# A change to a kernel

A Trainium2 kernel in raw Bass. Each change is traced through the code before it is run; then its result is given, and at the end why.

## The inputs

From the reference program:

~~~python
kernel_name = 'mk_xattn_ffn_d1_seqx_r2_444e0b'
~~~

The reference program's inputs, by name, type and shape:

~~~text
x: float32 [4, 2048, 512]
ctx_512: float32 [4, 77, 256]
L0_xattn_Wq: float32 [512, 512]
L0_xattn_bq: float32 [512]
L0_xattn_Wk: float32 [256, 512]
L0_xattn_bk: float32 [512]
L0_xattn_Wv: float32 [256, 512]
L0_xattn_bv: float32 [512]
L0_xattn_Wo: float32 [512, 512]
L0_xattn_bo: float32 [512]
L0_ffn_gate_w: float32 [8, 512]
L0_ffn_expert_w: float32 [8, 512, 512]
~~~

## The kernel

This version passes the check below. Parts that the changes do not touch are left out, as marked.

~~~python
import math
from contextlib import ExitStack
import concourse.bass as bass
from concourse import mybir
F32, F32R, F16, BF16, I32 = (mybir.dt.float32, mybir.dt.float32r, mybir.dt.float16,
                             mybir.dt.bfloat16, mybir.dt.int32)
ALU = mybir.AluOpType
ACT = mybir.ActivationFunctionType
X = mybir.AxisListType.X
P = 128
B, LQ, DM = 4, 2048, 512
LK, DC = 77, 256
H = 16
DK = DM // H
E = 8
EPS = 1e-5
KT = DM // P
CT = DC // P
HG = P // DK
TPC = 4
CH = TPC * P
NCHUNK = B * LQ // CH
CPB = NCHUNK // B
P_DVE = 2
KR = 3 * DK + 1
VR = 96
VC = DK + 1
NTOK = B * LQ
REGION = NTOK + P
ROW = DM + 3
C_RSTD, C_NMR, C_ID = DM, DM + 1, DM + 2
NTILE = NTOK // P + E
UNROLL = 8
NAHEAD = 2
SCALE = 1.0 / float(DK) ** 0.5
TOP = 16384.0
TOP_QK = 2048.0
ROW_ONE = 16384.0
ZEROS_MADE = 4
def order(text):
    names = [(w.rstrip("0123456789"), w) for w in text.split()]
    return [(kind, *(int(d) for d in w[len(kind):])) for kind, w in names]
STEPS = order("""
    T0 T1 NM C0 T2 C1 T3 O0 C2 S00 S01 Q0 S02 S03 O1 S10 M00 C3 S11 M01 Q1 S12 PV0 S13 M02 GC M03 M10 S20 S21 M11 M12
    O2 M13 S22 S23 Q2 R S30 S31 PV1 M20 Q3 S32 M21 S33 M22 PV2 M23 O3 M30 GX PV3 M31 M32 M33
""")
VECTOR = order("""
    T0 T1 NM C0 T2 C1 K T3 O0 B0 P00 P01 C2 Q0 O1 M00 B1 L0 C3 M01 L1 P10 P11 L2 Q1 M02 GC M03 L3 M10 M11 H P20 LE P21
    M12 V00 V01 O2 M13 B2 Q2 R V10 V11 M20 SL P30 Q3 V20 M21 M22 M23 V21 P31 O3 M30 B3 GX VE V30 M31 M32 M33 V31
""")
SCALAR = order("""
    T0 T1 C0 T2 C1 T3 S00 S01 C2 Q0 S02 S03 C3 S10 S11 Q1 S12 S13 EX0 S20 S21 S22 S23 Q2 X0 S30 S31 Q3 S32 X1 X2 S33 X3
""")
GPSIMD = order("""
    A0 A1 A2 P02 P03 A3 P12 P13 F P22 P23 P32 P33 G D
""")
STEPS_FIRST = order("""
    CX0 CX1 K0 K1 K2 K3 T0 AT T1 T2 AB CG DV0 T3 DV1 Q0 BT M00 M01 Q1 M02 DV2 M03 M10 M11 BB Q2 Q3 M12 M13 M20 DV3 M21
# ... lines 59 to 71 stand in the diff
""")
STEPS_ZERO = order("""
    GY NM DW0 T0 T1 T2 T3 S00 S01 DW1 DW2 S02 DW3 S03 Q0 S10 S11 M00 PV0 M01 S12 M02 Q1 S13 S20 DT M03 S21 M10 PV1 S22
    M11 M12 S23 Q2 M13 DG S30 S31 Q3 M20 M21 DB S32 M22 S33 M23 PV2 M30 DK M31 GX M32 M33 PV3
""")
VECTOR_ZERO = order("""
    GY NM DV2 DW0 DV3 T0 T1 WO0 T2 T3 P00 P01 DW1 DW2 CV L0 DW3 Q0 WO1 M00 P10 L1 V00 M01 M02 Q1 P11 V01 L2 P20 DT M03
    M10 P21 M11 V10 L3 M12 WO2 LE Q2 M13 DG P30 P31 Q3 M20 M21 V11 WO3 DB M22 M23 V20 M30 DK V21 M31 GX M32 M33 V30
    V31 GB
""")
SCALAR_ZERO = order("""
    DV3 WO1 T0 T1 T2 T3 S00 S01 S02 S03 Q0 S10 WO2 S11 S12 Q1 S13 S20 S21 S22 WO3 S23 Q2 S30 DG S31 Q3 EX2 X0 S32 S33
    X1 X2 EX3 X3
""")
GPSIMD_ZERO = order("""
    P02 P03 P12 P13 P22 F P23 P32 P33 TR A0 A1 A2 A3
""")
STEPS_LAST = order("""
    NM C0 C1 C2 C3 O0 S00 S01 O1 S02 GC S03 S10 O2 R S11 S12 O3 S13 E00 E01 PV0 S20 S21 S22 E02 S23 PV1 E03 S30 E10
    E11 S31 S32 S33 PV2 PV3
""")
VECTOR_LAST = order("""
    NM C0 C1 C2 C3 O0 B0 O1 P00 GC H P01 P10 O2 B1 R B2 O3 P11 V00 E00 SL E01 P20 V01 E02 P21 B3 V10 E03 VE P30 P31
    V11 V20 V21 E10 V30 V31 E11
""")
SCALAR_LAST = order("""
    C0 C1 C2 C3 S00 S01 S02 S03 S10 S11 S12 S13 E00 E01 S20 S21 E02 S22 S23 E03 S30 S31 S32 S33 E10 E11
""")
STEPS_END = order("""
    E12 C0 C1 C2 C3 E13 E20 E21 GC O0 R E22 E23 O1 E30 E31 O2 E32 O3 E33 E40 E41 E42 E43 E50 TT E51 E52 E53 E60 E61
    E62 E63 E70 E71 E72 E73
""")
VECTOR_END = order("""
    E12 C0 C1 C2 C3 E13 E20 E21 GC H O0 R PD TA E22 E23 B0 O1 E30 B1 VF0 E31 SL O2 E32 O3 B2 B3 E33 VF1 E40 E41 E42
    E43 E50 TT E51 E52 E53 E60 E61 E62 E63 E70 E71 E72 E73
""")
SCALAR_END = order("""
    E12 C0 C1 C2 C3 E13 E20 E21 E22 E23 E30 E31 E32 E33 E40 E41 E42 E43 E50 E51 E52 E53 E60 E61 E62 E63 E70 E71 E72
    E73
""")
FRONT, CORE, TAIL = {"T", "Q", "M", "GX"}, {"NM", "S", "PV", "P", "V", "K", "A"}, {"C", "O", "GC", "R", "B", "H", "VE", "SL", "G", "D"}
NEXT = {"X", "L", "LE", "F"}
SUMS = {"EX"}
BANKED = {"T", "C", "NM", "Q", "M", "O", "GX", "GC", "R", "E", "DW", "DT", "DG", "DB", "DK", "GY", "TT"}
SPLIT = {"T", "C", "Q", "E", "DG"}
WB, SB = 4, 2
LOADED = CPB * (B - 1)
def steps_of(front, core, tail, new=False, table=STEPS, sums=False):
    return [s for s in table if (s[0] in FRONT and front) or (s[0] in CORE and core) or (s[0] in TAIL and tail)
            or (s[0] in NEXT and new) or (s[0] in SUMS and sums)]
assert VECTOR.index(("GC",)) < VECTOR.index(("GX",))
assert STEPS[-1] == ("M", KT - 1, TPC - 1)
for _pe, _dve, _act in ((STEPS, VECTOR, SCALAR), (STEPS_FIRST, VECTOR_FIRST, SCALAR_FIRST),
                        (STEPS_ZERO, VECTOR_ZERO, SCALAR_ZERO), (STEPS_LAST, VECTOR_LAST, SCALAR_LAST), (STEPS_END, VECTOR_END, SCALAR_END)):
    for _kinds, _table in ((BANKED, _dve), (SPLIT, _act)):
        assert [s for s in _pe if s[0] in _kinds] == [s for s in _table if s[0] in _kinds]
STARTS = {id(STEPS): (STEPS_FIRST, STEPS_ZERO), id(VECTOR): (VECTOR_FIRST, VECTOR_ZERO),
          id(SCALAR): (SCALAR_FIRST, SCALAR_ZERO), id(GPSIMD): (GPSIMD_FIRST, GPSIMD_ZERO)}
ENDINGS = {id(STEPS): (STEPS_LAST, STEPS_END), id(VECTOR): (VECTOR_LAST, VECTOR_END),
           id(SCALAR): (SCALAR_LAST, SCALAR_END)}
class Chunk:
    def __init__(self, b, c):
        self.b, self.c = b, c
    def plus(self, k):
        return Chunk(self.b, self.c + k)
    @property
    def static(self):
        return isinstance(self.b, int)
    @property
# ... lines 141 to 160 left out
    def number(self, what, kinds):
        own = [s for s in self.steps() if s[0] in kinds]
        first, second, full = (len([s for s in t if s[0] in kinds])
# ... lines 164 to 167 left out
        if self.is_(0):
            return first + k
        if self.is_(NCHUNK):
            before = len([s for s in STEPS_LAST if s[0] in kinds])
            return first + second + full * (NCHUNK - 2) + before + k
        return (self.n - 1) * full + (first + second + k)
def build(nc, x, ctx, Wq, bq, Wk, bk, Wv, bv, Wo, bo, gate_w, expert_w, out):
# ... lines 175 to 178 left out
    def sem(name):
        if name not in sems:
            sems[name] = es.enter_context(nc.semaphore(name))
        return sems[name]
# ... lines 183 to 247 left out
    place = {"q_st": 0, "spare": 16384, "pp": 32768, "pf": 49152, "cc": 57344, "cT": 65536, "nmT": 73728, "xt3": 75776,
# ... lines 249 to 281 left out
    def load_keys(eng, b, dst, name, parts=range(3)):
        for part in parts:
            half = part // 2
            for j in range(HG):
                src = k_nat[half][j * DK:(j + 1) * DK, :, bass.ds(b, 1), :].rearrange("p g a s -> p (g a) s")
                eng.dma_start(dst[part * DK:(part + 1) * DK, j:H:HG, :], src).then_inc(sem(name), 16)
    def build_k(tt, b):
        for j in range(HG):
            src = k_nat[0][j * DK:(j + 1) * DK, :, bass.ds(b, 1), :].rearrange("p g a s -> p (g a) s")
            ins = tt.tensor_copy(k_cur[j * DK:(j + 1) * DK, :, j * LK:(j + 1) * LK], src)
        ins.then_inc(sem("k_built"), 1)
    def stack_k(tt, b):
        wait_alone(tt, "keys_in", 16 * 3 * HG * b)
        tt.tensor_copy(k_now[0:3 * DK, :, :], k_next[0:3 * DK, :, :]).then_inc(sem("stack_built"), 1)
    def copy_v(b):
        for dst, src in zip(v_now, v_all):
            ins = nc.vector.tensor_copy(dst[:], src[:, bass.ds(b, 1), :, :].rearrange("p a h k -> p (a h) k"))
        ins.then_inc(sem("v_built"), 1)
    row = at("row", [P, UNROLL, ROW], F32, "cc")
    tab = at("tab", [P, 2, NTILE], I32, "q_st", 16384 - 576)
    def first_row(sp, t):
        return sp.value_load(tab[0:1, 0, bass.ds(t, 1)], min_val=0, max_val=E * REGION)
    def load_rows(sp, first, u):
        sp.dma_start(row[:, u, :], rows[bass.ds(first, P), :]).then_inc(sem(f"row_in{u}"), 16)
    with ExitStack() as st:
        q_st = at("q_st", [P, H, CH], F16, "q_st")
        nmT = at("nmT", [H, CH], F16, "nmT")
        pf = at("pf", [LK, HG, CH], F32, "pf")
        pp = [at(f"p_{s}", [VR, 2, HG, CH], F16, "pp", n * 8192) for n, s in enumerate(("hi", "lo"))]
        cc = at("cc", [P, TPC, DM], F32, "cc")
        cT = [at(f"cT_{s}", [P, KT, CH], F16, "cT", n * 4096) for n, s in enumerate(("hi", "lo"))]
        used_up = [0]
        def late(name, shape, dt=F32):
            size = 4 * math.prod(shape[1:])
            used_up[0] += -(-size // 32) * 32
            assert used_up[0] <= 16384 - 576
            return at(name, shape, dt, "q_st", used_up[0] - -(-size // 32) * 32)
        zrow = late("zrow", [P, ROW])
        row_p = late("row_p", [P, 1])
        region = late("region", [P, E])
        ntf = late("ntf", [P, E])
        nti = late("nti", [P, E], I32)
        sums = [late(f"sums{n}", [P, 4 + E]) for n in range(4)]
        jump = late("jump", [P, E])
        start = late("start", [P, 1])
        pair = late("pair", [P, 2, E])
        cols = late("cols", [P, 2])
        pads = late("pads", [P, E], I32)
        sbank = [st.enter_context(nc.psum_tensor(f"scoresT{c}", [P, 512], F32)) for c in range(SB)]
        obank = [st.enter_context(nc.psum_tensor(f"pv{c}", [P, 512], F32)) for c in range(2)]
        wbank = [st.enter_context(nc.psum_tensor(f"work{c}", [P, 512], F32)) for c in range(WB)]
        blk = st.enter_context(nc.Block())
        def spare(name, shape, dt, where):
            return at(name, shape, dt, "spare", where)
        raw_q = at("raw_q", [P, KT, DM], F32, "cc")
        raw_o = at("raw_o", [P, KT, DM], F32, "xt3")
        woT = at("woT", [P, KT, DM], F32, "cT")
        cx = at("cx", [LK, B, DC], F32, "pf")
        raw_k = at("raw_k", [P, CT, DM], F32, "pf", 4096)
        kf = at("kf", [P, KT, B, LK], F32, "q_st")
        raw_v = spare("raw_v", [P, CT, DM], F32, 0)
        cxT = spare("cxT", [P, CT, B, LK], F32, 4096)
        bmat = spare("bmat", [P, 2, KT, P], F32, 6592)
        wgT = spare("wgT", [E, DM], F32, 10688)
        gT = spare("gT", [P, KT, E], F32, 12736)
        wgf = spare("wgf", [P, KT, E], F32, 12864)
        g8 = spare("g8", [E, DM], F32, 12992)
        onesf = spare("onesf", [P, P], F32, 15040)
        gmean = spare("gmean", [E, 1], F32, 15552)
        bvec = spare("bvec", [P, 4, KT], F32, 15584)
# ... lines 352 to 358 stand in the diff
        diag_a = spare("diag_a", [2, 2], BF16, 15840)
        diag_b = spare("diag_b", [4, 4], BF16, 15872)
        bound = spare("bound", [P, 6], F32, 15904)
        zero = spare("zero", [P, 1], F32, 15936)
        ebuf = [slot_at(f"ebuf_{n}", [P, 2, DM], F32, 5 + n, SLOT // 2) for n in range(2)]
        scale_bank = sbank[1]
        v_bank = [obank[1], obank[0], sbank[0], sbank[1]]
        v_order = [0, 1, 2, 3]
        pieces = expert_w.rearrange("e (t p) h -> (e t) p h", p=P)
        def sum_number(i, k):
            return k if i.before_loop else i.n + 3
        def sum_par(i, k):
            return k % 2 if i.before_loop else (i.slot + 1) % 2
        def piece(p):
            return pieces[bass.ds(2 * p, 2), :, :].rearrange("a p h -> p a h")
        full = steps_of(True, True, True)
        assert len([st_ for st_ in full if st_[0] in BANKED]) % WB == 0
        def use(i, *what):
            return i.number(what, BANKED)
        def bank_of(i, *what):
            return wbank[i.number(what, BANKED) % WB]
        def iterations(eng, iteration):
            iteration(Chunk(0, -1))
            iteration(Chunk(0, 0))
            for n in range(1, NCHUNK + 1):
                iteration(Chunk((n - 1) // CPB, (n - 1) % CPB + 1))
        def has_ln(i):
            return i.n + 2 < NCHUNK
        class OwnCount:
            def __init__(self, per):
                self.per, self.before, self.done, self.base = per, 0, 0, 0
            def begin(self, i):
                self.before += self.done
                self.base = self.before
                self.done = 0
            def value(self):
                return self.base + self.done
        def p_lo(tt, eng, i, g, j):
            wait_alone(eng, "exp_done", H * i.n + g * HG + j + 1 + SB)
            return tt.tensor_tensor(pp[1][0:LK, g % 2, j, :], pf[:, j, :], pp[0][0:LK, g % 2, j, :], ALU.subtract)
        @blk.sync
        def _(sp):
            def load(dst, src, name):
                sp.dma_start(dst, src).then_inc(sem(name), 16)
            def prologue():
                load(cx[:], ctx.rearrange("b s d -> s b d"), "ld_cx")
                load(raw_k[:], Wk.rearrange("(t p) n -> p t n", p=P), "ld_wk")
                for t in range(TPC):
                    load(xt[0][:, t, :], x[0, t * P:(t + 1) * P, :], "x_in0" if t == TPC - 1 else f"x_first{t}")
                for k in range(KT):
                    load(raw_q[:, k, :], Wq[k * P:(k + 1) * P, :], f"ld_wq{k}")
                load(raw_v[:], Wv.rearrange("(t p) n -> p t n", p=P), "ld_wv")
                load(raw_o[:], Wo.rearrange("(t p) n -> p t n", p=P), "ld_wo")
                load(xt[1][:], xv[1], "x_in1")
                load(bo_rep[:], bo.rearrange("(a n) -> a n", a=1).to_broadcast([P, DM]), "ld_bo_rep")
                with nc.allow_non_contiguous_dma(reason="two bias vectors by feature"):
                    load(bvec[:, BV, :], bv.rearrange("(t p) -> p t", p=P), "ld_bias")
                    load(bvec[:, BO, :], bo.rearrange("(t p) -> p t", p=P), "ld_bias")
                load(xt[2][:], xv[2], "x_in2")
                for k in range(2):
                    load(ebuf[k][:], piece(k), f"e_pre{k}")
                load(er_pre[:], expert_w[E - 1].rearrange("(t p) h -> p t h", p=P), f"e_in{E - 1}")
            def stack_queries(i, g):
                if i.is_(-1) and g >= 2:
                    return
                if g % 2 and not i.is_(-1):
                    wait_alone(sp, "scores_ready", H * i.n + (g + 1) * HG)
                if g % 2 or i.n < 1 or i.n > LOADED:
                    sp.wait_ge(sem("work_used"), use(i, "Q", g) + 1)
                if g % 2:
                    stack_pair(g // 2)
            def stack_pair(pair):
                for part, half in ((0, 0), (1, 1), (2, 0)):
                    for j in range(HG):
                        sp.dma_start(
                            q_st[part * DK:(part + 1) * DK, 2 * pair * HG + j:2 * (pair + 1) * HG:HG, :],
# ... lines 435 to 488 left out
        def _(pool):
# ... lines 490 to 608 left out
            for half in range(2):
                two = slice(2 * half, 2 * half + 2)
# ... lines 611 to 621 left out
        def _(pe):
# ... lines 623 to 627 left out
            def value_heads(b):
                if b == 0:
                    pe.wait_ge(sem("ld_wv"), 16)
                if b == 1:
                    pe.wait_ge(sem("gT_ready"), 1)
# ... lines 633 to 636 left out
            def context(k):
# ... lines 638 to 648 left out
                ins.then_inc(sem("g_filled"), 1)
            def keys(g):
# ... lines 651 to 656 left out
            def scale_step(kind):
# ... lines 658 to 665 left out
                if kind == "BT":
                    pe.wait_ge(sem("mb_ready"), 1)
                    pe.wait_ge(sem("scale_a"), 1)
                    nc.tensor.transpose(scale_bank[0:4, 0:P], mb[:], ident[:]).then_inc(sem("b_turned"), 1)
# ... lines 670 to 673 left out
            first = {"CX": context, "CG": gate, "K": keys, "DV": value_heads}
            def product(dst, a, bm, first=True, final=True):
                for n, (ia, ib) in enumerate(HL):
                    ins = nc.tensor.matmul(dst, a[ia], bm[ib], start=first and n == 0, stop=final and n == 2)
# ... lines 678 to 716 left out
            def banked(i, kind, *at):
# ... lines 718 to 769 left out
                if kind == "DW":
                    k, = at
                    for f in range(KT):
                        ins = nc.tensor.transpose(ps[:, f * P:(f + 1) * P], raw_o[:, f, k * P:(k + 1) * P], ident[:])
                    return ins
                if kind == "DT":
                    used(i, "DW", KT - 1)
                    return sum_of(ps[0:E, :], [(gT[:, k, :], woT[:, k, :]) for k in range(KT)])
# ... lines 778 to 782 left out
                if kind == "DB":
                    pe.wait_ge(sem("bmat_ready"), 1)
                    return sum_of(ps[:, :], [(bmat[:, 1, k, :], raw_o[:, k, :]) for k in range(KT)])
# ... lines 786 to 795 left out
                    return ins
                if kind == "TT":
                    pe.wait_ge(sem("columns_ready"), 1)
                    for n in range(2):
                        ins = nc.tensor.transpose(ps[0:1, n * P:(n + 1) * P], cols[:, n:n + 1], ident[:])
                    return ins
                pe.wait_ge(sem("one_hot"), i.n)
                for t in range(TPC):
                    for s_ in range(t + 1):
                        nc.tensor.matmul(ps[:, t * E:(t + 1) * E], tri[:] if s_ == t else ones[:], oh[:, s_, :],
                                         start=s_ == 0, stop=s_ == t)
                for s_ in range(TPC):
                    ins = nc.tensor.matmul(ps[:, TPC * E:(TPC + 1) * E], ones[:], oh[:, s_, :],
                                           start=s_ == 0, stop=s_ == TPC - 1)
                if i.is_(NCHUNK - 3):
                    pe.wait_ge(sem("e_maxed"), 1)
                    ins = nc.tensor.transpose(ps[0:1, P:2 * P], mx_e[:], ident[:])
                if i.is_(NCHUNK - 2):
                    pe.wait_ge(sem("e_max"), 1)
                    ins = nc.tensor.matmul(ps[:, P:P + 1], ones[0:1, :], mx_2[:], start=True, stop=True)
                return ins
            def iteration(i):
                for kind, *at in i.steps():
                    if kind == "S":
                        scores(i, *at)
                    elif kind == "PV":
                        values(i, *at)
                    elif kind in first:
                        first[kind](*at)
                    elif kind in ("AT", "AB", "BT", "BB"):
                        scale_step(kind)
                    else:
                        banked(i, kind, *at).then_inc(sem("work_filled"), 1)
            iterations(pe, iteration)
        @blk.scalar
        def _(act):
            def prologue():
                with nc.allow_non_contiguous_dma(reason="two bias vectors by feature"):
                    act.dma_start(bvec[:, BK, :], bk.rearrange("(t p) -> p t", p=P)).then_inc(sem("ld_bk"), 16)
                    act.dma_start(bvec[:, BQ, :], bq.rearrange("(t p) -> p t", p=P)).then_inc(sem("ld_bq"), 16)
                act.dma_start(g8[:], gate_w).then_inc(sem("ld_gate"), 16)
            def clear(n):
                act.wait_ge(sem("zero_ready"), 1)
                flat = pp[n][:].rearrange("p a j s -> p (a j s)").bitcast(F32)
                nc.scalar.activation(flat, zero[0:VR, :].to_broadcast([VR, HG * CH]), ACT.Copy)
            def context():
                act.wait_ge(sem("cx_filled"), 1)
                nc.scalar.activation(cxT[:, 0, :, :], sbank[0][:, 0:B * LK].rearrange("p (b s) -> p b s", b=B), ACT.Copy)\
                    .then_inc(sem("cxT0"), 1)
            def keys(g):
                if g == 0:
                    act.wait_ge(sem("ld_bk"), 16)
                act.wait_ge(sem("k_filled"), g + 1)
                nc.scalar.activation(kf[:, g, :, :], wbank[g][:, 0:B * LK].rearrange("p (b s) -> p b s", b=B),
                                     ACT.Identity, bias=bvec[:, BK, g:g + 1]).then_inc(sem("k_drained"), 1)
            def first_rows(t):
                normalised_x(Chunk(0, 0), t)
            def scaled(dst, src, col):
                return nc.scalar.activation(dst, src, ACT.Identity, scale=scl[0:src.shape[0], col:col + 1])
            def query_weight(g):
                act.wait_ge(sem("scale_a"), 1)
                scaled(wq[0][:, :, g * P:(g + 1) * P], raw_q[:, :, g * P:(g + 1) * P], S_WQ).then_inc(sem("wq_hi"), 1)
            def key_hi():
                act.wait_ge(sem("scale_a"), 1)
                act.wait_ge(sem("k_nat_clear"), 1)
                scaled(k_nat[0][:, :, 0:B, :], kf[:], S_K).then_inc(sem("k_hi"), 1)
            def value_hi(b):
                act.wait_ge(sem("scale_b"), 1)
                act.wait_ge(sem("v_clear"), 1)
# ... lines 865 to 870 stand in the diff
            def bias_columns():
                act.wait_ge(sem("ld_bias"), 2 * 16)
                nc.scalar.activation(bmat[:], bvec[:, BO:BV + 1, :].unsqueeze(3).to_broadcast([P, 2, KT, P]),
                                     ACT.Copy).then_inc(sem("bmat_ready"), 1)
            act.nop().then_inc(sem("exp_done"), SB)
            def normalised_x(n, t):
                if t == 0:
                    act.wait_ge(sem("factors_ready"), n.n + 1)
                nc.scalar.activation(xn[:, t, :], xt[n.slot][:, t, :], ACT.Identity, scale=rstd[:, t:t + 1],
                                     bias=nmr[:, t:t + 1]).then_inc(sem("xn_ready"), 1)
            def sum_piece(i, k):
                par = sum_par(i, k)
                src = ebuf[par][:]
                if i.before_loop and k >= 2:
                    act.wait_ge(sem(f"e_in{E - 1}"), 16)
                    src = er_pre[:, 2 * par:2 * par + 2, :]
                else:
                    loads = 1 if i.before_loop else i.b * (CPB // 2) + (i.c + 1) // 2 + 1
                    act.wait_ge(sem(f"e_pre{par}"), 16 * loads)
                if not i.before_loop or k >= 2:
# ... lines 891 to 897 stand in the diff
                        first[kind](*at)
                    elif kind == "EX":
                        sum_piece(i, *at)
                    elif kind == "X":
                        act.wait_ge(sem("work_filled"), use(i, "T", *at) + 1)
                        normalised_x(i.plus(2), *at)
                    elif kind in SPLIT:
                        act.wait_ge(sem("work_filled"), use(i, kind, *at) + 1)
                        ps = bank_of(i, kind, *at)
                        if kind == "E":
                            e, k = at
                            if (e, k) == (0, 0):
                                act.wait_ge(sem("e_scale"), 1)
                                act.wait_ge(sem("work_used"), use(Chunk(B - 1, CPB - 1), "O", TPC - 1) + 1)
                            ins = nc.scalar.activation(e_w[:, e, 0, k, :], ps[:, :], ACT.Identity,
                                                       scale=scl[:, S_E:S_E + 1])
                        elif kind == "DG":
                            flat = ps[:, 0:KT * E]
                            nc.scalar.activation(wgf[:].rearrange("p k e -> p (k e)"), flat, ACT.Copy)
                            ins = scaled(wg[0][:].rearrange("p k e -> p (k e)"), flat, S_WG)
                        elif kind == "Q":
                            ins = nc.scalar.activation(q[0][:, at[0], :], ps[:, :], ACT.Identity,
                                                       bias=bq_s[:, at[0]:at[0] + 1])
                        else:
                            dst = (xnT if kind == "T" else cT)[0][:, :, at[0] * P:(at[0] + 1) * P]
                            ins = nc.scalar.activation(dst, ps[:, :].rearrange("p (k n) -> p k n", k=KT), ACT.Copy)
                        ins.then_inc(sem("hi_ready"), 1)
                    elif kind == "S":
                        g, j = at
                        G = KT * i.n + g
                        if j == 0:
                            act.wait_ge(sem("values_ready"), 2 * G + 2)
                        if j < P_DVE:
                            act.wait_ge(sem("p_lo_ready"), P_DVE * (G - 1) + j + 1 + HG)
                        else:
                            act.wait_ge(sem("p_lo_pool"), (HG - P_DVE) * (G - 1) + j - P_DVE + 1 + HG)
                        n = g * HG + j
                        act.wait_ge(sem("scores_ready"), H * i.n + n + 1)
                        nc.scalar.activation(pf[:, j, :], sbank[n % SB][0:LK, :], ACT.Exp, scale=exp_scale[0:LK, :])
                        nc.scalar.activation(pp[0][0:LK, g % 2, j, :], sbank[n % SB][0:LK, :], ACT.Exp,
                                             scale=exp_scale[0:LK, :]).then_inc(sem("exp_done"), 1)
            prologue()
            iterations(act, iteration)
        @blk.vector
        def _(dve):
            own = OwnCount(21)
            def mark(ins):
                own.done += 1
                ins.then_inc(sem("dve_step"), 1)
            def do(ins):
                mark(ins)
                dve.wait_ge(sem("dve_step"), own.value())
            dve.nop().then_inc(sem("stack_built"), 1)
            dve.nop().then_inc(sem("normalised"), 2)
            dve.nop().then_inc(sem("values_ready"), 4)
            dve.nop().then_inc(sem("pay_stats"), 1)
            dve.nop().then_inc(sem("p_lo_ready"), HG)
            dve.nop().then_inc(sem("p_lo_pool"), HG)
            def ln_stats(n, t):
                if t == 0:
                    dve.wait_ge(sem(f"x_in{n.slot}"), 16 * (n.batch + 1))
                ins = nc.vector.bn_stats(bst[:, t, :], xt[n.slot][:, t, :])
                if t == TPC - 1:
                    mark(ins)
            def ln_end(n):
                wait_alone(dve, "dve_step", own.value())
                if not n.is_(0):
                    wait_alone(dve, "std_ready", n.n)
                for t in range(TPC):
# ... lines 967 to 1002 left out
            def banked(i, kind, *at):
                dve.wait_ge(sem("work_filled"), use(i, kind, *at) + 1)
                ps = bank_of(i, kind, *at)
                if kind == "M":
                    g, t = at
                    return nc.vector.tensor_reduce(negmax[:, t, g * HG:(g + 1) * HG],
                                                   ps[:, 0:HG * LK].rearrange("p (j s) -> p j s", j=HG), X, ALU.max,
# ... lines 1010 to 1012 left out
                if kind == "DW":
                    return nc.vector.tensor_copy(woT[:, at[0], :], ps[:, :])
# ... lines 1015 to 1055 left out
            def expert_max(ps):
                once(nc.vector.tensor_reduce(mx_1[:], ps[0:1, P:2 * P], X, ALU.max))
# ... lines 1058 to 1061 left out
            def expert_scale(ps):
                c = slice(S_E, S_E + 1)
# ... lines 1064 to 1075 left out
            def one_hot(i):
                if i.is_(NCHUNK - 3):
                    dve.wait_ge(sem("e_summed"), 2 * E)
                    nc.vector.tensor_reduce(mx_e[:], e_sum[:], X, ALU.max).then_inc(sem("e_maxed"), 1)
                dve.wait_ge(sem("work_used"), use(i, "GC") + 1)
                do(nc.vector.tensor_reduce(lmax[:], lg[:], X, ALU.max))
                do(nc.vector.tensor_tensor(lg[:], lg[:], lmax[:].unsqueeze(2).to_broadcast([P, TPC, E]), ALU.is_ge))
                do(nc.vector.tensor_tensor(lg[:], lg[:], weight8[:].unsqueeze(1).to_broadcast([P, TPC, E]), ALU.mult))
                do(nc.vector.tensor_reduce(lmax[:], lg[:], X, ALU.max))
# ... lines 1085 to 1091 left out
            def ln2_half(i, half):
# ... lines 1093 to 1095 left out
                two = slice(2 * half, 2 * half + 2)
# ... lines 1097 to 1107 left out
            def slots(i):
# ... lines 1109 to 1111 left out
                do(nc.vector.tensor_reduce(slotf[:], lg[:], X, ALU.add))
# ... lines 1113 to 1115 left out
            XY = mybir.AxisListType.XY
            early = steps(dve, "dve_prep")
            def absmax(dst, src, axis=XY):
                return nc.vector.tensor_reduce(dst, src, axis, ALU.max, apply_absolute_value=True)
            def clear(half):
# ... lines 1121 to 1124 left out
            def clear_small():
                nc.vector.memset(zero[:], 0.0).then_inc(sem("zero_ready"), 1)
                early(nc.vector.memset(mb[:], 0.0))
# ... lines 1128 to 1134 left out
            def context():
                dve.wait_ge(sem("cx_filled"), 2)
                nc.vector.tensor_copy(cxT[:, 1, :, :], sbank[1][:, 0:B * LK].rearrange("p (b s) -> p b s", b=B))\
                    .then_inc(sem("cxT1"), 1)
            def gate_mean():
                dve.wait_ge(sem("ld_gate"), 16)
                early(nc.vector.tensor_reduce(gmean[:], g8[:], X, ALU.add))
                early(nc.vector.tensor_scalar(gmean[:], gmean[:], 1.0 / DM, None, ALU.mult))
                nc.vector.tensor_scalar(g8[:], g8[:], gmean[:, 0:1], None, ALU.subtract).then_inc(sem("gate_centred"), 1)
            def gate_copy():
                dve.wait_ge(sem("g_filled"), 1)
                nc.vector.tensor_copy(gT[:].rearrange("p k e -> p (k e)"), obank[0][:, 0:KT * E])\
                    .then_inc(sem("gT_ready"), 1)
            def context_max():
                dve.wait_ge(sem("ld_cx"), 16)
                absmax(mb[0:LK, 0:1], cx[:])
            def bias_max():
                dve.wait_ge(sem("ld_bq"), 16)
                early(absmax(mq[:, KT:KT + 1], bvec[:, BQ, :], X))
                nc.vector.tensor_scalar(mq[:, KT:KT + 1], mq[:, KT:KT + 1], 1.0 / DM, None, ALU.mult)\
                    .then_inc(sem("mq_ready"), 1)
            def first_stats(t):
                dve.wait_ge(sem("x_in0" if t == TPC - 1 else f"x_first{t}"), 16)
                ins = nc.vector.bn_stats(bst[:, t, :], xt[0][:, t, :])
                if t == TPC - 1:
                    early(ins)
            def first_stats_end():
                for t in range(TPC):
                    ins = nc.vector.bn_aggr(mv[:, t, :], bst[:, t, :])
                early(ins)
                nc.vector.tensor_scalar(ve[:], mv[:, :, 1], EPS, None, ALU.add).then_inc(sem("ln_stats"), 1)
            def query_max(k):
                dve.wait_ge(sem(f"ld_wq{k}"), 16)
                absmax(mq[:, k:k + 1], raw_q[:, k, :], X).then_inc(sem("mq_ready"), 1)
            def key_max():
                dve.wait_ge(sem("k_drained"), KT)
                absmax(ma[:, 0:1], kf[:].rearrange("p g b s -> p (g b s)"), X).then_inc(sem("ma_ready"), 1)
            def a_maxima():
                dve.wait_ge(sem("mq_ready"), KT + 1)
                nc.vector.tensor_reduce(ma[:, 1:2], mq[:], X, ALU.max).then_inc(sem("ma_ready"), 1)
            def reduced(top, ps, diag, name):
                early(nc.vector.tensor_reduce(top[:], ps, X, ALU.max))
                n = top.shape[0]
                nc.vector.tensor_scalar(diag[:], ident[0:n, 0:n], top[:], None, ALU.mult).then_inc(sem(name), 1)
            def powers(c, src):
                early(nc.vector.tensor_scalar(bound[:, c], src, 1e-25, None, ALU.max))
                early(nc.vector.tensor_scalar(inv[:, c].bitcast(I32), bound[:, c].bitcast(I32), 0x7F800000, None,
                                              ALU.bitwise_and))
            def a_reduced():
                dve.wait_ge(sem("a_turned"), 1)
                reduced(top_a, scale_bank[0:2, 0:P], diag_a, "diag_a")
            def a_scales():
                dve.wait_ge(sem("a_spread"), 1)
                c = slice(S_K, S_WQ + 1)
                powers(c, scale_bank[:, P:P + 2])
                nc.vector.tensor_scalar(inv[:, S_K:S_K + 1], inv[:, S_K:S_K + 1], 1.0 / TOP_QK, None, ALU.mult)
                early(nc.vector.tensor_scalar(inv[:, S_WQ:S_WQ + 1], inv[:, S_WQ:S_WQ + 1], 2.0 * DM / TOP_QK, None,
                                              ALU.mult))
                early(nc.vector.reciprocal(scl[:, c], inv[:, c]))
                nc.vector.tensor_scalar(bq_s[:], bvec[:, BQ, :], scl[:, S_WQ:S_WQ + 1], None, ALU.mult)
                nc.vector.scalar_tensor_tensor(out=exp_scale[:], in0=inv[:, S_WQ:S_WQ + 1], scalar=SCALE,
                                               in1=inv[:, S_K:S_K + 1], op0=ALU.mult, op1=ALU.mult)\
                    .then_inc(sem("scale_a"), 1)
            def query_weight(g):
                dve.wait_ge(sem("wq_hi"), g + 1)
                cols = slice(g * P, (g + 1) * P)
                low(wq[1][:, :, cols], raw_q[:, :, cols], scl[:, S_WQ:S_WQ + 1], wq[0][:, :, cols])\
                    .then_inc(sem("wq_lo"), 1)
            def key_lo():
                dve.wait_ge(sem("k_hi"), 1)
# ... lines 1205 to 1220 stand in the diff
                reduced(top_b, scale_bank[0:4, 0:P], diag_b, "diag_b")
            def b_scales():
                dve.wait_ge(sem("b_spread"), 1)
                early(nc.vector.tensor_copy(mb[:], scale_bank[:, P:P + 4]))
                nc.vector.tensor_copy(bound[:, S_WO:S_G + 1], mb[:, 2:4])
                nc.vector.scalar_tensor_tensor(out=bound[:, S_V:S_V + 1], in0=mb[:, 0:1], scalar=float(DC),
                                               in1=mb[:, 1:2], op0=ALU.mult, op1=ALU.mult)
                early(nc.vector.scalar_tensor_tensor(out=bound[:, S_WG:S_WG + 1], in0=mb[:, 2:3], scalar=float(DM),
                                                     in1=mb[:, 3:4], op0=ALU.mult, op1=ALU.mult))
                c = slice(S_V, S_WG + 1)
                powers(c, bound[:, c])
                early(nc.vector.tensor_scalar(inv[:, c], inv[:, c], 1.0 / TOP, None, ALU.mult))
                early(nc.vector.reciprocal(scl[:, c], inv[:, c]))
                nc.vector.tensor_tensor(inv_y[:], inv[:, S_WO:S_WO + 1], inv[:, S_V:S_V + 1], ALU.mult)
                nc.vector.tensor_tensor(inv_gc[:], inv[:, S_WG:S_WG + 1], inv[:, S_V:S_V + 1], ALU.mult)\
                    .then_inc(sem("scale_b"), 1)
            def gate_split():
                early(nc.vector.tensor_scalar(gt[0][:], gT[:], scl[:, S_G:S_G + 1], None, ALU.mult))
                low(gt[1][:], gT[:], scl[:, S_G:S_G + 1], gt[0][:]).then_inc(sem("gate_split"), 1)
            def value_lo(b):
                dve.wait_ge(sem("v_hi"), b + 1)
                low(v_all[1][0:LK, b, :, 0:DK], v_bank[b][0:LK, :].rearrange("p (h k) -> p h k", h=H),
                    scl[0:LK, S_V:S_V + 1], v_all[0][0:LK, b, :, 0:DK]).then_inc(sem("v_split"), 1)
            def first_values():
                dve.wait_ge(sem("v_split"), B)
                copy_v(0)
            def output_weight(k):
                dve.wait_ge(sem("wo_hi"), k + 1)
                low(wo[1][:, k, :], raw_o[:, k, :], scl[:, S_WO:S_WO + 1], wo[0][:, k, :]).then_inc(sem("wo_lo"), 1)
            def gate_sums():
                n = 0
                dve.wait_ge(sem("work_used"), use(Chunk(0, 0), "DK") + 1)
                early(nc.vector.scalar_tensor_tensor(out=gx[:, n], in0=gx[:, n], scalar=inv[:, S_G:S_G + 1],
                                                     in1=gate_c[:].unsqueeze(1).to_broadcast([P, TPC, E]),
# ... lines 1255 to 1261 stand in the diff
                "P": lambda i, g, j: p_lo(nc.vector, dve, i, g, j).then_inc(sem("p_lo_ready"), 1), "V": normalise, "B": ln2_stats, "VE": ln2_end, "VF": ln2_half, "H": one_hot, "SL": slots,
                "PD": pad_rows, "TA": tiles_of_experts,
                "L": lambda i, t: ln_stats(i.plus(2), t), "LE": lambda i: ln_end(i.plus(2)),
            }
            def iteration(i):
                own.begin(i)
                for kind, *at in i.steps(VECTOR):
                    if kind in first:
                        first[kind](*at)
                    elif kind in SPLIT:
                        lo(i, kind, *at)
                    elif kind in BANKED:
                        banked(i, kind, *at).then_inc(sem("work_used"), 1)
                    elif kind == "K":
                        if i.slot == CPB - 1 and not i.is_(NCHUNK - 1):
                            dve.wait_ge(sem("work_used"), use(i.plus(-1), "M", KT - 1, TPC - 1) + 1)
                            build_k(nc.vector, i.plus(1).batch)
                    else:
                        own_parts[kind](i, *at)
                        if (kind, *at) == ("V", KT - 1, 1) and i.slot == CPB - 1 and not i.is_(NCHUNK - 1):
                            copy_v(i.plus(1).batch)
            iterations(dve, iteration)
    U = UNROLL
    with ExitStack() as st:
        xn2 = at("xn2", [P, U, DM], F32, "q_st", 16384)
        x2T = [at(f"x2T_{s}", [P, 2, KT, P], F16, "pf", n * 2048) for n, s in enumerate(("hi", "lo"))]
        res = at("res", [P, U, DM], F32, "pp")
        tbank = [st.enter_context(nc.psum_tensor(f"mt{i}", [P, 512], F32)) for i in range(2)]
        obank2 = [st.enter_context(nc.psum_tensor(f"mo{i}", [P, 512], F32)) for i in range(2)]
        blk = st.enter_context(nc.Block())
        assert NTILE % U == 0
        def tiles(eng, body):
            with eng.Fori(0, NTILE // U - 1) as k:
                for u in range(U):
                    body(k * U + u, k, u)
            for u in range(U):
                body(NTILE - U + u, NTILE // U - 1, u)
        def has(t):
            return not isinstance(t, int) or t < NTILE
        @blk.sync
        def _(sp):
            for u in range(NAHEAD, U):
                load_rows(sp, first_row(sp, u), u)
            with sp.Fori(1, NTILE // U) as k:
                for u in range(U):
                    sp.wait_ge(sem(f"out{u}"), 16 * k)
                    load_rows(sp, first_row(sp, k * U + u), u)
        @blk.gpsimd
        def _(pool):
            def add(t, u):
                wait_alone(pool, "xn2_ready", t + 1)
                nc.gpsimd.tensor_tensor(row[:, u, 0:DM], row[:, u, 0:DM], xn2[:, u, :], ALU.add)\
                    .then_inc(sem("sum_ready"), 1)
            def body(t, k, u):
                if has(t + 1):
                    add(t + 1, (u + 1) % U)
                wait_alone(pool, "res_ready", t + 1 + 2)
                nc.gpsimd.indirect_dma_start(
                    out=out_rows, out_offset=bass.IndirectOffsetOnAxis(ap=row[:, u, C_ID:C_ID + 1].bitcast(I32), axis=0),
                    in_=res[:, u, :], in_offset=None, bounds_check=NTOK - 1, oob_is_err=False)\
                    .then_inc(sem(f"out{u}"), 16)
            add(0, 0)
            tiles(pool, body)
            for u in range(U):
                wait_alone(pool, f"out{u}", 16 * (NTILE // U))
        @blk.tensor
        def _(pe):
            HL = ((0, 0), (1, 0), (0, 1))
# ... lines 1330 to 1405 left out
~~~

## The check

Each version is built for the chip and then run in the instruction-level simulator with its race detector on. The run must end, and the outputs must be finite and agree with the reference within bounds. A version can fail by a data race, a semaphore race, a deadlock, NaN or inf, wrong values, a read of memory that it has not written, or a refusal by the build. The simulator fills memory that was never written with NaN and refuses most reads of bytes that still belong to an earlier tile.

## Change 1, to the kernel above

~~~diff
--- before.py
+++ after.py
@@ -59,13 +59,12 @@
     M22 M23 M30 M31 M32 M33
 """)
 VECTOR_FIRST = order("""
-    VC0 Z KZ VC1 CM CB ST0 ST1 GM ST2 ST3 MQ0 BQ SA MQ1 MQ2 MQ3 OM0 MK MA L0 AR OM1 L1 AS T0 T1 L2 GT T2 WQ0 T3 OM2
-    OM3 L3 BM WQ1 Q0 M00 KL BR LE WQ2 M01 Q1 M02 M03 WQ3 BS M10 GS M11 DV0 Q2 DV1 Q3 M12 M13 M20 M21 M22 M23 M30 M31
-    M32 M33
+    VC0 Z KZ VC1 CM CB ST0 ST1 GM ST2 ST3 MQ0 BQ SA MQ1 MQ2 MQ3 MK MA L0 AR L1 AS T0 T1 L2 GT T2 WQ0 T3 L3 BM WQ1 Q0
+    M00 KL BR LE WQ2 M01 Q1 M02 M03 WQ3 BS M10 GS M11 DV0 Q2 DV1 Q3 M12 M13 M20 M21 M22 M23 M30 M31 M32 M33
 """)
 SCALAR_FIRST = order("""
-    PZ0 CA KE0 KE1 KE2 KE3 XN0 XN1 XN2 T0 T1 T2 XN3 WQ0 T3 KH BV WQ1 Q0 WQ2 PZ1 WQ3 Q1 X0 DV0 Q2 DV1 Q3 EX0 X1 DV2 X2
-    EX1 WO0 X3
+    PZ0 CA KE0 KE1 KE2 KE3 XN0 XN1 XN2 T0 T1 T2 XN3 WQ0 T3 OS0 OS1 KH BV WQ1 Q0 WQ2 PZ1 WQ3 Q1 X0 DV0 Q2 DV1 Q3 EX0 X1
+    DV2 X2 EX1 WO0 X3
 """)
 GPSIMD_FIRST = order("""
     LN VO KC F KD
@@ -352,7 +351,7 @@
         BQ, BK, BO, BV = range(4)
         mq = spare("mq", [P, KT + 1], F32, 15648)
         ma = spare("ma", [P, 2], F32, 15680)
-        mo = spare("mo", [P, KT], F32, 15712)
+        mo = spare("mo", [P, 2], F32, 15712)
         mb = spare("mb", [P, 4], F32, 15744)
         top_a = spare("top_a", [2, 1], F32, 15776)
         top_b = spare("top_b", [4, 1], F32, 15808)
@@ -865,6 +864,12 @@
                 act.wait_ge(sem("v_filled"), b + 1)
                 scaled(v_all[0][0:LK, b, :, 0:DK], v_bank[b][0:LK, :].rearrange("p (h k) -> p h k", h=H), S_V)\
                     .then_inc(sem("v_hi"), 1)
+            def output_sum(k):
+                if k == 0:
+                    act.wait_ge(sem("ld_wo"), 16)
+                part = slice(2 * k, 2 * k + 2)
+                nc.scalar.activation(woT[:, part, :], raw_o[:, part, :], ACT.Abs, accum_out=mo[:, k:k + 1])\
+                    .then_inc(sem("wo_summed"), 1)
             def output_weight(k):
                 act.wait_ge(sem("scale_b"), 1)
                 scaled(wo[0][:, k, :], raw_o[:, k, :], S_WO).then_inc(sem("wo_hi"), 1)
@@ -891,7 +896,8 @@
                     act.wait_ge(sem("e_summed"), sum_number(i, k) - 1)
                 nc.scalar.activation(ebuf[par][:], src, ACT.Abs, accum_out=e_sum[:, bass.ds(sum_number(i, k), 1)])\
                     .then_inc(sem("e_summed"), 1)
-            first = {"PZ": clear, "CA": context, "KE": keys, "XN": first_rows, "WQ": query_weight, "KH": key_hi, "DV": value_hi, "WO": output_weight, "BV": bias_columns}
+            first = {"PZ": clear, "CA": context, "KE": keys, "XN": first_rows, "WQ": query_weight, "KH": key_hi, "DV": value_hi, "WO": output_weight, "BV": bias_columns,
+                     "OS": output_sum}
             def iteration(i):
                 for kind, *at in i.steps(SCALAR):
                     if kind in first:
@@ -1205,16 +1211,11 @@
                 low(k_nat[1][:, :, 0:B, :].rearrange("p g b s -> p g (b s)"), kf[:].rearrange("p g b s -> p g (b s)"),
                     scl[:, S_K:S_K + 1], k_nat[0][:, :, 0:B, :].rearrange("p g b s -> p g (b s)"))\
                     .then_inc(sem("k_lo"), 1)
-            def output_max(k):
-                if k == 0:
-                    dve.wait_ge(sem("ld_wo"), 16)
-                ins = absmax(mo[:, k:k + 1], raw_o[:, k, :], X)
-                if k == KT - 1:
-                    early(ins)
             def b_maxima():
                 dve.wait_ge(sem("ld_wv"), 16)
                 absmax(mb[:, 1:2], raw_v[:])
-                nc.vector.tensor_reduce(mb[:, 2:3], mo[:], X, ALU.max)
+                dve.wait_ge(sem("wo_summed"), 2)
+                nc.vector.tensor_tensor(mb[:, 2:3], mo[:, 0:1], mo[:, 1:2], ALU.max)
                 absmax(mb[:, 3:4], gT[:]).then_inc(sem("mb_ready"), 1)
             def b_reduced():
                 dve.wait_ge(sem("b_turned"), 1)
@@ -1255,7 +1256,7 @@
                                                      op0=ALU.mult, op1=ALU.add))
             first = {"Z": clear_small, "CB": context, "VC": clear_values, "KZ": clear_keys, "GM": gate_mean, "GT": gate_copy,
                      "CM": context_max, "BQ": bias_max, "ST": first_stats, "SA": first_stats_end, "MQ": query_max,
-                     "MK": key_max, "MA": a_maxima, "AR": a_reduced, "AS": a_scales, "WQ": query_weight, "KL": key_lo, "OM": output_max, "BM": b_maxima,
+                     "MK": key_max, "MA": a_maxima, "AR": a_reduced, "AS": a_scales, "WQ": query_weight, "KL": key_lo, "BM": b_maxima,
                      "BR": b_reduced, "BS": b_scales, "GS": gate_split, "DV": value_lo, "CV": first_values,
                      "WO": output_weight, "GB": gate_sums}
             own_parts = {
~~~

### Trace

1. The diff, hunk by hunk.
 - VECTOR_FIRST loses OM0 to OM3. SCALAR_FIRST gains OS0 and OS1 after T3 and before KH.
 - `mo` goes from [P, KT] to [P, 2] F32 at spare offset 15712.
 - ScalarE gains `output_sum(k)`. It waits on `ld_wo`, reads `raw_o`, writes `woT[:, 2k:2k+2, :]` as a dump and `mo[:, k:k+1]` as accumulator, and increments the new semaphore `wo_summed`.
 - ScalarE's `first` table gains "OS".
 - VectorE loses `output_max`, with its `ld_wo` wait and its one `early`. `b_maxima` waits `wo_summed` >= 2 and takes `tensor_tensor` max of the two columns into `mb[:, 2:3]`.
 - VectorE's `first` table loses "OM".

2. Tables. `order` turns "OS0" into ("OS", 0) and "OS1" into ("OS", 1). The module assertion compares only BANKED kinds with the VectorE table and SPLIT kinds with the ScalarE table. OS and OM belong to neither, so the compared lists do not move. The order T0 T1 T2 T3 Q0 to Q3 in SCALAR_FIRST is kept. The body of `steps()` is left out, but the printed `if kind in first` branch catches OS before SPLIT.

3. Shapes and operands. For k=0 `part` is 0:2 and for k=1 it is 2:4, so [P, 2, 512] is read from `raw_o` and written to `woT`, and together they cover KT=4 blocks. Each output column is [P, 1]. This is the form of `sum_piece`, whose source is also [P, 2, DM] with `ACT.Abs` and a one-column `accum_out`. All operands are in SBUF, fp32, on 128 partitions. `mo` takes 8 bytes from 15712 and `mb` starts at 15744. The `tensor_tensor` reads two columns starting on partition 0, the same quadrant, so the hang rule for differing quadrants is not met.

4. Is `raw_o` landed when it is read? One DMA, `load(raw_o[:], ..., "ld_wo")`, adds 16, and OS0 waits 16. OS1 follows on the same ScalarE sequencer, so that wait covers it too. The DMA page says only the full 16 means all data landed, which is the value used.

5. The removed VectorE wait on `ld_wo` had other dependants. VectorE's `output_weight(k)` reads `raw_o` after `wo_hi` >= k+1, and ScalarE produces `wo_hi` after OS0's wait. TensorE's DW transposes read `raw_o` in STEPS_ZERO. TensorE passed BT in STEPS_FIRST, where it waits `mb_ready`; that is incremented after VectorE's `wo_summed` >= 2, which follows `ld_wo`. DB reads `raw_o` after the same BT. Each reader still has a chain.

6. Who else owns `woT`? It sits at "cT", 65536 with KT*DM*4 = 8192 bytes, ending at 73728 where `nmT` starts. `cc` (`raw_q`) ends at 65536, so it does not reach in. `cT` hi and lo are written by kind C, which appears in neither STEPS_FIRST nor STEPS_ZERO. The real `woT` values come from VectorE's DW0 to DW3 in VECTOR_ZERO. Could DW0's write cross OS's dump? VectorE passed `wo_summed` >= 2 in BM, an iteration earlier, and both increments ride on the activations. The write-after-write is ordered. Tensors placed in lines 249 to 281 are left out; nothing printed puts another at "cT" during the first iteration.

7. `mo` and the semaphore. ScalarE alone increments `wo_summed`, twice, and the one wait asks for 2, so no partial count can satisfy it. The accumulator column is read under the same protocol `one_hot` uses: `e_summed` >= 2*E, then `e_sum` is reduced. Each `mo` column has one writer. Whether the accumulator starts at zero for each instruction is not settled by the Trainium skill. In the printed lines `e_sum` gets different columns from successive instructions, and carry-over would only enlarge a bound that must not be too small.

8. Deadlock. VectorE at BM waits for ScalarE's OS1, behind T3. ScalarE's T3 waits for `work_filled` of T3 from TensorE. TensorE runs `T0 AT T1 T2 AB CG DV0 T3 DV1 Q0 BT`, so T3 lies ahead of BT, the step needing BM. Before T3, AT and AB need VectorE's MA and AR; DV0 needs `ld_wv`; CG feeds GT. In VECTOR_FIRST these VectorE steps stand ahead of BM, as do AS, T0 to T2, WQ0 and T3. ScalarE's WQ0 needs `scale_a` from AS, also earlier. XN0 to XN3 need factors fed by SA, earlier too. VectorE's L3 needs only `x_in1`. BS needs `b_spread`, after BM and unmoved. No cycle appears.

9. `early` loses one use. The helper's body is left out, but it is called as a counting wrapper, and removing a call shortens the sequence. No printed line waits on `dve_prep` by a constant.

10. Values. `mb[:, 2]` was the largest |Wo| in a partition; now it is the larger of two sums of 1024 absolute values. A sum is never below its largest term, so `bound` stays an upper bound and fp16 cannot overflow. Does the looser scale ruin the split? For normal data the sum is about 850 sigma against a maximum near 4.5 sigma, a factor near 200. Scaled `wo` drops by about that factor, typically to near 18. Its high half errs by about 2^-12 relative, leaving a residual near 0.004 that fp16 still holds to about 2e-6. That is about 1e-7 relative.

11. The S_WG bound is `mb2 * DM * mb3`, so it grows 200 times as well. Against sums of 512 products with rms about 22 sigma², the bound is near 512*900*4, about 1.8 million. Scaled `wg` is then about 0.2 to 0.4. The residual is at most about 1e-4, partly fp16 subnormal with step 6e-8, giving about 1.5e-7 relative if subnormals are kept. `inv_y` and `inv_gc` are built from the same `inv`, so powers of two cancel exactly. The gate's argmax would rarely move at that error.

12. Weighing. The riskiest new access is the dump into `woT`; `dve.wait_ge(sem("wo_summed"), 2)` in BM closes it before DW writes. What remains is the thinner fp16 margin in `wg` and the unseen placements. Neither yields a shown fault, so the forecast is a pass, with wrong values as the residual risk.

Verdict before the run: it passes the check (chance of passing: 83 in 100).

### Result

The version failed with a data race.

~~~text
RaceCondition: Single-core race (core 0)
READ(gT_103) without proper synchronization with prior op WRITE(gT_103) which is DVE instruction #44, but this READ is only synchronized with DVE instructions through #40.
Prior Instruction I-13305 : DVE TensorCopy wait:S[g_filled]>=1 out=[dt.float32@gT_103_set:[[32, 128], [1, 32]]] in=[dt.float32@pv0_set:[[512, 128], [1, 32]]]  update:S[gT_ready]++1
Current Instruction I-13317 : DVE TensorReduce out=[dt.float32@mb_112_set+3:[[4, 128], [1, 1]]] in=[dt.float32@gT_103_set:[[32, 128], [8, 4], [1, 8]]] op=AluOpType.max axis=AxisListType.XY apply_absolute_value=True  update:S[mb_ready]++1
~~~

## Trying a fix

The message names VectorE's `TensorReduce` in `b_maxima`, which reads `gT` for `mb[:, 3:4]`. Its writer is the copy in `gate_copy`, instruction #44, and nothing synchronises the reader beyond #40. VECTOR_FIRST runs `AS T0 T1 L2 GT`; the last `early` of AS stands before GT. Later `wq_hi` waits reach `scale_a`, likely #40, with T0, T1 and L2 as #41 to #43. The deleted `output_max(3)` called `early` after GT and before BM, and that same-engine wait covered #44. The new `wo_summed` wait says nothing about the copy. The repair must make BM wait for the copy's completion. `gT_ready` rides on that copy, so waiting there at the reader is the direct cure. `gate_split` reads `gT` later, behind `b_turned`, which follows `mb_ready`, and needs nothing more.

~~~diff
--- before.py
+++ after.py
@@ -1217,4 +1217,5 @@
                 dve.wait_ge(sem("wo_summed"), 2)
                 nc.vector.tensor_tensor(mb[:, 2:3], mo[:, 0:1], mo[:, 1:2], ALU.max)
+                dve.wait_ge(sem("gT_ready"), 1)
                 absmax(mb[:, 3:4], gT[:]).then_inc(sem("mb_ready"), 1)
             def b_reduced():
~~~

The copy raises `gT_ready` once and GT precedes BM on the same engine, so the wait is always satisfied and orders the write before the reduce. It changes no count and no space. `bq_s` is still covered through `scale_a` and `wq_hi`. The remaining risk is another access in a left-out helper that leaned on the removed `early`, an unseen tenant of the `woT` bytes, or the reduced precision of the looser bound. Chance of passing: 85 in 100.

The patched version passed the check.

The pass confirms that the missing order was between the copy and BM's read of `gT`; the patched version was not run on a chip. The wait cures the fault and keeps the whole change. It asks for the copy alone, though every later VectorE instruction stands behind it too. It could also stand at the top of `b_maxima`, which would hold its first two results back as well. The count from #40 to #43 rests on left-out bodies, and the run does not test it; that `early` waits is concluded below, since its body is left out too.

## Why change 1 failed

The rule is in the message and in the Trainium skill's VectorE page: program order on one engine does not make a read-after-write safe. The kernel before the change passes with the same copy and the same reduce. The VectorE steps removed between them held only the maxima and the `early` in OM3, since the `ld_wo` wait stood in OM0, ahead of GT, and counts a DMA. So that `early` supplied the order, although its body is not printed. The same page measured stale reads for consecutive instructions and says that one intervening VectorE op removes them. Several stand here, so harm on a chip is unclear.

The trace in hindsight. Step 9 went wrong: "`early` loses one use ... removing a call shortens the sequence." It treated the call as a counter and asked only whether a constant wait would miss its count. It never asked which earlier writes that call ordered. Step 5 listed the dependants of the removed `ld_wo` wait but not those of the removed `early`. Step 12 carried the miss on: it took the dump into `woT` as the riskiest access and left only the fp16 margin and the unseen placements open.

The code pointed to the fault: in the new table `GT T2 WQ0 T3 L3 BM` no step between GT and BM prints an `early`, while `b_maxima` reads `gT` on the engine that wrote it.

Step 3's line on `tensor_tensor` and step 10's on the bound stand. Step 11's estimates of scaled `wg` rest on assumed normal data; the patched version keeps those scales and passes, so wrong values were no second fault in this check.

To carry over. When a removed step contained a completion wait on its own engine, for read-after-write list every earlier write on that engine and check that each later reader still has a wait or an explicit drain covering it.
